# A change to a kernel

A Trainium2 kernel in raw Bass. Each change is traced through the code before it is run; then its result is given, and at the end why.

## The inputs

From the reference program:

~~~python
kernel_name = 'mk_gnn_preln_d4_gnn_r8_570dd1'
~~~

The reference program's inputs, by name, type and shape:

~~~text
x: float32 [6250, 64]
src: int32 [206250]
dst: int32 [206250]
edge_attr_32: float32 [206250, 32]
edge_attr_64: float32 [206250, 64]
L0_gnn_beta: float32 [1]
L1_gnn_eps: float32 [1]
L1_gnn_W1: float32 [64, 128]
L1_gnn_b1: float32 [128]
L1_gnn_gamma1: float32 [128]
L1_gnn_beta1: float32 [128]
L1_gnn_W2: float32 [128, 64]
L1_gnn_b2: float32 [64]
L1_gnn_gamma2: float32 [64]
L1_gnn_beta2: float32 [64]
L2_gnn_W_e: float32 [160, 64]
L2_gnn_b_e: float32 [64]
L2_gnn_W_v: float32 [128, 64]
L2_gnn_b_v: float32 [64]
~~~

## The kernel

This version passes the check below. Parts that the changes do not touch are left out, as marked.

~~~python
import numpy as np
import concourse.bass as bass
from concourse import mybir
from contextlib import ExitStack
F32 = mybir.dt.float32
I32 = mybir.dt.int32
I16 = mybir.dt.int16
F16 = mybir.dt.float16
ALU = mybir.AluOpType
ACT = mybir.ActivationFunctionType
AX = mybir.AxisListType
N, E, D = 6250, 206250, 64
D_EDGE = 32
P = 128
NT = -(-N // P)
NPAD = P * NT
NROWS = NPAD + P
G = 14
C = -(-E // (P * G))
NS = 4
GROUPS = C // NS
T = C * G
EC = G * P
W = 64
NO_NODE = 16384
MAX_PASSES = N // W + 1
BIG = 1.0e30
LN_EPS = BN_EPS = 1e-5
ROW0 = D + 2
ST0 = 2 * D + 3
S_DEN, S_MAX, S_EA, S_DEG = D, D + 1, D + 2, 2 * D + 2
NQ = -(-NPAD // 512)
PAIRS = T // 2
CP = G // 2
PW = 12
PH = PW // 2
CR = 4
CU = 4
CW = W + PW
NB = 224
SPLIT = 2.0 ** 11
assert C % NS == 0 and NS % 2 == 0 and N + W <= NROWS and G % 2 == 0 and NPAD % (2 * NB) == 0
assert C % CU == 0 and CU * CP % CR == 0 and CU % 2 == 0 and CR + 3 <= CP
def gnn_layers(nc, x_in, src_c, dst_c, dst_r, ea32_t, ea64_c, beta, eps, w1, b1, gamma1, beta1,
               w2, b2, gamma2, beta2, w_e, b_e, w_v, b_v, out):
    ctx = ExitStack()
    with ctx:
        def sb(name, shape, dt=F32):
            return ctx.enter_context(nc.sbuf_tensor(name, shape, dt))
        def ps(name, shape):
            return ctx.enter_context(nc.psum_tensor(name, shape, F32))
        def sem(name):
            return ctx.enter_context(nc.semaphore(name))
        def dram(name, shape, dt=F32):
            return nc.dram_tensor(name, shape, dt, kind="Internal").ap()
# ... lines 56 to 89 left out
        iota_col = sb("iota_col", [P, 2])
        base0 = sb("base0", [1, C], I32)
        base = sb("base", [1, C], I32)
        spans = sb("spans", [P, C, 2])
        stat = sb("stat", [P, 8])
        stat2 = sb("stat2", [P, 2 * CP])
        passes = sb("passes", [1, 2], I32)
        idx = sb("idx", [P, NS, G], I32)
        g = sb("g", [P, NS, G, ROW0])
        onehot = sb("onehot", [P, 2, G, W])
        weighted = sb("weighted", [P, G, W])
        product = sb("product", [P, G, W])
        edge_space = sb("edge_space", [P, 4 * EC])
        lhs = edge_space[0:W + D_EDGE, 0:2 * EC].rearrange("w (s e) -> w s e", s=2)
        off_window = edge_space[0:W, 2 * EC:4 * EC].rearrange("w (s e) -> w s e", s=2)
        drow = sb("drow", [W, 2, EC], I16)
        ea = sb("ea", [P, 2, G, D + 1])
        win = sb("win", [W + D_EDGE, 2, D])
        sc = sb("sc", [P, 2, 4, G])
        st_in = sb("st_in", [W, ST0])
        st_out = sb("st_out", [W, ST0])
        mrg = sb("mrg", [W, 2, 8])
        rel16 = weighted[:, :, :].rearrange("p g w -> p (g w)").bitcast(I16)[:, 0:EC]
        key, key_next, src_row = hT[:, 0:T], hT[:, T:2 * T], hT[:, 2 * T:3 * T]
        pair_min, pair_max = h_flat[:, 0:PAIRS + 2], h_flat[0:1, PAIRS + 2:2 * PAIRS + 2]
        offset = h_flat[0:1, 2 * PAIRS + 2:3 * PAIRS + 2].bitcast(I32)
        quotient, dst, place = (edge_space[:, i * T:(i + 1) * T] for i in range(3))
        iota_wide, offset_f = edge_space[:, 3 * T:3 * T + PW * NT], edge_space[0:1, 3 * T + 600:3 * T + 600 + PAIRS]
        one16 = tmp[:, :, :].rearrange("p t f -> p (t f)").bitcast(F16)
        iota16 = one16[:, 0:PW * NT]
        hot_dst = one16[:, 600:600 + 2 * CR * PW * NT].rearrange("p (s n) -> p s n", s=2 * CR)
        iota_tiles = edge_space[:, 0:P * G // 2].bitcast(F16).rearrange("p (n g) -> p n g", g=G)
        hot_next = edge_space[:, T:T + NT * G].bitcast(F16).rearrange("p (s n g) -> p s n g", s=2, g=G)
        hot_src = arena[:, 3840:3840 + P * G].bitcast(F16).rearrange("p (s n g) -> p s n g", s=2, g=G)
        src_row16 = hT[:, 3 * T:3 * T + PAIRS + CP].bitcast(F16)
        key_next16 = edge_space[:, 6300:6300 + PAIRS + CP].bitcast(F16)
        chunk_counts = [arena[:, i * 1920:i * 1920 + CW * NT // 2].bitcast(F16) for i in range(2)]
        parts = g[:, :, :, :].rearrange("p s g f -> p (s g f)").bitcast(F16)[:, 0:NT * 2 * D] \
            .rearrange("p (t f) -> p t f", f=2 * D)
        blocks = [space.bitcast(F16).rearrange("p (w a) -> p w a", a=NT)
                  for space in (arena[:, 0:NB * NT // 2], edge_space[:, 0:NB * NT // 2])]
        ps_x = ps("ps_x", [P, 16, W])
        ps_t = ps("ps_t", [P, 16, P])
        ps_ab = ps("ps_ab", [P, 2, 512])
        ps_a, ps_b = ps_ab[:, 0, :], ps_ab[:, 1, :]
        turned = ps_t[:, :, :].rearrange("p a b -> p (a b)")[:, 0:G * W].rearrange("p (g w) -> p g w", w=W)
        pair_banks = [ps_t[:, 0:8, :].rearrange("p (b x) c -> p b (x c)", b=2),
                      ps_t[:, 8:16, :].rearrange("p (b x) c -> p b (x c)", b=2),
                      ps_x[:, :, :].rearrange("p (b x) c -> p b (x c)", b=2), ps_ab[:, :, :]]
        banks = [ps_t[:, 4 * i:4 * i + 4, :].rearrange("p a b -> p (a b)") for i in range(4)]
        def iota_rows():
            return iota_row[:, 1, :].rearrange("p (o w) -> p o w", o=1).to_broadcast([P, G, W])
        def per_edge(a):
            return a.rearrange("p (g o) -> p g o", o=1).to_broadcast([P, G, W])
        def per_node(a):
            return a.rearrange("p (t o) -> p t o", o=1).to_broadcast([P, NT, D])
        def node_rows(table, width):
            return table[0:NPAD, 0:width].rearrange("(p t) f -> p t f", t=NT)
# ... lines 148 to 162 left out
        def bump(which, ins, by=1):
            ins.then_inc(which, by)
            counts[which.name] = counts.get(which.name, 0) + by
            return counts.get(which.name, 0)
        def at(which):
            return counts.get(which.name, 0)
        def link(eng, ins):
            eng.wait_ge(s_vec, bump(s_vec, ins))
# ... lines 171 to 173 left out
                def load(dst, src):
                    bump(s_load, sp.dma_start(dst, src), 16)
# ... lines 176 to 198 left out
            def _(pool):
                pool.memset(ident[:, :], 0.0).then_inc(s_pool, 1)
                pool.wait_ge(s_pool, 1)
                pool.affine_select(out=ident[:, :], in_=ident[:, :], compare_op=ALU.not_equal, fill=1.0,
                                   base=0, pattern=[[-1, P]], channel_multiplier=1).then_inc(s_pool, 1)
                pool.iota(iota_row[:, 0, :], pattern=[[1, W]], base=0, channel_multiplier=0,
                          allow_small_or_imprecise_dtypes=True).then_inc(s_pool, 1)
                pool.iota(iota_col[:, 0:1], pattern=[[0, 1]], base=0, channel_multiplier=1,
                          allow_small_or_imprecise_dtypes=True).then_inc(s_pool, 1)
                pool.wait_ge(s_pool, 4)
            @block.vector
            def _(dve):
                dve.memset(ea[:, :, :, D:D + 1], 1.0)
                dve.memset(wsd_sb[D:D + 1, 0:D], 0.0)
                link(dve, dve.memset(tmp[:, :, :], 0.0))
                dve.wait_ge(s_load, at(s_load))
# ... lines 215 to 264 left out
            def _(dve):
                link(dve, dve.memset(arena[:, :], 0.0))
                link(dve, dve.memset(state[:, :, S_MAX:S_MAX + 1], -BIG))
                counts["zeroed"] = at(s_vec)
            @block.sync
            def _(sp):
                sp.wait_ge(s_vec, counts["zeroed"])
                bump(s_store, sp.dma_start(node_rows(state0, ST0), state), 16)
                bump(s_store, sp.dma_start(state0[NPAD:NROWS, :], state[:, 0, :]), 16)
                bump(s_store, sp.dma_start(edge_counts[:, N * NT:NPAD * NT],
                                           tmp[:, :, :].rearrange("p t f -> p (t f)").bitcast(F16)
                                           [:, 0:(NPAD - N) * NT]), 16)
                for table in sums + win_rows:
                    bump(s_store, sp.dma_start(node_rows(table, D), tmp[:, :, :]), 16)
                    bump(s_store, sp.dma_start(table[NPAD:NROWS, :], tmp[:, 0, :]), 16)
                sp.wait_ge(s_store, at(s_store))
        def layernorm_relu():
            mean, var = col[:, 0, :], col[:, 1, :]
            with nc.Block() as block:
                @block.vector
                def _(dve):
                    link(dve, dve.tensor_reduce(mean, x[:, :, :], AX.X, ALU.add))
                    link(dve, dve.tensor_scalar(mean, mean, 1.0 / D, None, ALU.mult))
                    link(dve, dve.tensor_tensor(h[:, :, :], x[:, :, :], per_node(mean), ALU.subtract))
                    link(dve, dve.tensor_tensor(tmp[:, :, :], h[:, :, :], h[:, :, :], ALU.mult))
                    link(dve, dve.tensor_reduce(var, tmp[:, :, :], AX.X, ALU.add))
                    link(dve, dve.tensor_scalar(var, var, 1.0 / D, LN_EPS, ALU.mult, ALU.add))
                    counts["variance"] = at(s_vec)
                    dve.wait_ge(s_act, at(s_act) + 1)
                    link(dve, dve.reciprocal(var, var))
                    link(dve, dve.tensor_tensor(h[:, :, :], h[:, :, :], per_node(var), ALU.mult))
                    link(dve, dve.tensor_scalar(h[:, :, :], h[:, :, :], 0.0, None, ALU.max))
                @block.scalar
                def _(act):
                    act.wait_ge(s_vec, counts["variance"])
                    bump(s_act, act.activation(var, var, ACT.Sqrt))
        def transpose_nodes(rows, width, to):
# ... lines 302 to 304 left out
            with nc.Block() as block:
                @block.tensor
                def _(pe):
                    for n, t0 in enumerate(starts):
                        if n >= 2:
                            pe.wait_ge(s_vec, done + n - 1)
                        for t in range(t0, min(t0 + 4, NT)):
                            last = pe.transpose(banks[n % 2][0:width, (t - t0) * P:(t - t0 + 1) * P],
                                                rows[:, t, :], ident[:, :])
                        bump(s_pe, last)
                @block.vector
                def _(dve):
                    for n, t0 in enumerate(starts):
                        dve.wait_ge(s_pe, first + n + 1)
                        k = min(4, NT - t0)
                        bump(s_vec, dve.tensor_copy(
                            by_node[:, t0:t0 + k, :],
                            banks[n % 2][0:width, 0:k * P].rearrange("f (t p) -> f t p", t=k)))
                    dve.wait_ge(s_vec, at(s_vec))
        def project(weights, rows_in, to, bias, gamma, shift, width, stats):
            pe0, act0 = at(s_pe), at(s_act)
            mv, scale = bna[0:width, 0:2], bna[0:width, 2:3]
            with nc.Block() as block:
                @block.tensor
                def _(pe):
                    for q in range(NQ):
                        n = min(512, NPAD - 512 * q)
                        if q >= 2:
                            pe.wait_ge(s_act, act0 + q - 1)
                        bump(s_pe, pe.matmul(banks[q % 2][0:width, 0:n], weights,
                                             rows_in[:, 512 * q:512 * q + n], start=True, stop=True))
                @block.scalar
                def _(act):
                    for q in range(NQ):
                        n = min(512, NPAD - 512 * q)
                        act.wait_ge(s_pe, pe0 + q + 1)
                        bump(s_act, act.activation(to[:, 512 * q:512 * q + n], banks[q % 2][0:width, 0:n],
                                                   ACT.Identity, bias=bias))
                @block.vector
                def _(dve):
                    for q in range(NQ):
                        n = min(512, N - 512 * q)
                        dve.wait_ge(s_act, act0 + q + 1)
                        link(dve, dve.bn_stats(stats[0:width, q, :], to[:, 512 * q:512 * q + n]))
                    link(dve, dve.bn_aggr(mv, stats[0:width, :, :].rearrange("p q s -> p (q s)")))
                    link(dve, dve.tensor_scalar(scale, mv[:, 1:2], BN_EPS, None, ALU.add))
                    counts["variance"] = at(s_vec)
            with nc.Block() as block:
                @block.vector
                def _(dve):
                    dve.wait_ge(s_act, at(s_act) + 1)
                    link(dve, dve.reciprocal(scale, scale))
                    link(dve, dve.tensor_tensor(scale, scale, gamma, ALU.mult))
                    link(dve, dve.tensor_tensor(bna[0:width, 3:4], mv[:, 0:1], scale, ALU.mult))
                    link(dve, dve.tensor_tensor(bna[0:width, 4:5], shift, bna[0:width, 3:4], ALU.subtract))
                    counts["affine"] = at(s_vec)
                @block.scalar
                def _(act):
                    bump(s_act, act.activation(scale, scale, ACT.Sqrt))
                    act.wait_ge(s_vec, counts["affine"])
                    bump(s_act, act.activation(to, to, ACT.Relu, scale=scale, bias=bna[0:width, 4:5]))
                    act.wait_ge(s_act, at(s_act))
        def store_rows(pairs):
            with nc.Block() as block:
                @block.sync
                def _(sp):
                    for table, rows in pairs:
                        bump(s_store, sp.dma_start(table, rows), 16)
                    sp.wait_ge(s_store, at(s_store))
        def load_rows(rows, table):
            with nc.Block() as block:
                @block.sync
                def _(sp):
                    bump(s_load, sp.dma_start(rows, table), 16)
                    sp.wait_ge(s_load, at(s_load))
        e = {name: sem("e_" + name) for name in (
            "idx", "gathering", "rows0", "rows1", "rows2", "rows3", "loading", "rel0", "rel1", "attr0", "attr1",
            "win0", "win1", "hot", "columns", "dst", "product", "dot", "score", "spreading", "spread",
            "reducing", "top", "minus_top", "p", "turning", "turned", "weighted", "summed", "attr_summed",
            "state", "new_top", "pair", "scales", "scaled", "merged", "stored")}
        START = {"hot": 2, "dst": 2, "summed": 4, "attr_summed": 2, "turned": 2, "weighted": 1,
                 "merged": 1, "score": 1, "product": 1}
        def done(name, k):
            return k + 1 + START.get(name, 0)
        def start_counts(eng, *names):
            for name in names:
                eng.sem_inc(e[name], START[name])
        def start_windows():
            with nc.Block() as block:
                @block.vector
                def _(dve):
                    bump(s_vec, dve.tensor_copy(base[:, :], base0[:, :]))
                    bump(s_vec, dve.tensor_copy(iota_row[:, 1, :], iota_row[:, 0, :]))
                    link(dve, dve.tensor_copy(iota_col[:, 1:2], iota_col[:, 0:1]))
        def next_windows():
            with nc.Block() as block:
                @block.vector
                def _(dve):
                    dve.tensor_scalar(base[:, :], base[:, :], float(W), float(N), ALU.add, ALU.min)
                    dve.tensor_scalar(iota_row[:, 1, :], iota_row[:, 1, :], float(W), None, ALU.add)
                    dve.tensor_scalar(iota_col[:, 1:2], iota_col[:, 1:2], float(W), None, ALU.add)
        def over_windows(one_pass):
            start_windows()
            n = nc.values_load(passes[0:1, 1:2], min_val=1, max_val=MAX_PASSES)
            with nc.Fori(0, n):
                nc.gpsimd.dma_reset()
                nc.all_engine_barrier()
                for s in e.values():
                    nc.sync.sem_clear(s)
                nc.all_engine_barrier()
                one_pass()
                next_windows()
        def gather_chunks(pool, table, width):
            with pool.Fori(0, GROUPS) as i:
                for j in range(NS):
                    k = i * NS + j
                    pool.wait_ge(e["summed"], done("summed", k - NS))
                    pool.tensor_copy(idx[:, j, :], src_sb[:, bass.ds(k * G, G)]).then_inc(e["idx"], 1)
                    pool.wait_ge(e["idx"], k + 1)
                    pool.sem_inc(e["gathering"], 1)
                    for t in range(G):
                        pool.indirect_dma_start(
# ... lines 427 to 431 left out
        def window_of(eng, k):
            return eng.value_load(base[0:1, bass.ds(k, 1)], min_val=0, max_val=N)
        def attention_pass():
            def loads(i, j):
                return i * (NS * 8) + j // 2 * 16 + 16
            def over_chunks(eng, step):
                with eng.Fori(0, GROUPS - 1) as i:
                    for j in range(NS):
                        step(i, j, True)
                for j in range(NS):
                    step(GROUPS - 1, j, j < NS - 1)
            with nc.Block() as block:
                @block.gpsimd
                def _(pool):
                    gather_chunks(pool, h0_rows, ROW0)
                @block.sync
                def _(sp):
                    def load_destinations(k, s):
                        sp.wait_ge(e["hot"], done("hot", k - 2))
                        sp.sem_inc(e["loading"], 1)
                        sp.dma_start(drow[:, s, :], rel_rows[bass.ds(k, 1), :]
                                     .to_broadcast([W, EC])).then_inc(e[f"rel{s}"], 16)
                    def load_window(k, s):
                        window = window_of(sp, k)
                        sp.wait_ge(e["dst"], done("dst", k - 2))
                        sp.sem_inc(e["loading"], 1)
                        sp.dma_start(win[0:W, s, :], win_rows[0][bass.ds(window, W), :]
                                     ).then_inc(e[f"win{s}"], 16)
                    def load_attributes(k, s):
                        sp.wait_ge(e["attr_summed"], done("attr_summed", k - 2))
                        sp.sem_inc(e["loading"], 1)
                        sp.dma_start(ea[:, s, :, 0:D], ea64_c[bass.ds(k, 1), :, :, :]
                                     .rearrange("o p g f -> (o p) g f")).then_inc(e[f"attr{s}"], 16)
                    def step(i, j, more):
                        k, s = i * NS + j, j % 2
                        rows = state0[bass.ds(window_of(sp, k), W), :]
                        sp.dma_start(st_in[:, :], rows).then_inc(e["state"], 16)
                        if not (type(i) is int and j >= NS - 3):
                            load_destinations(k + 3, 1 - s)
                            load_window(k + 3, 1 - s)
                        if not (type(i) is int and j >= NS - 2):
                            load_attributes(k + 2, s)
                        sp.wait_ge(e["merged"], done("merged", k))
                        sp.sem_inc(e["loading"], 1)
                        sp.dma_start(rows, st_out[:, :]).then_inc(e["stored"], 16)
                        sp.wait_ge(e["stored"], k * 16 + 16)
                        sp.sem_inc(e["loading"], 1)
                    for k in range(2):
                        load_destinations(k, k)
# ... lines 481 to 484 left out
                    over_chunks(sp, step)
                @block.tensor
                def _(pe):
                    start_counts(pe, "dst", "summed", "attr_summed", "turned")
                    def spread_rows(i, j):
                        k, s = i * NS + j, j % 2
                        pe.wait_ge(e["hot"], done("hot", k))
                        pe.wait_ge(e[f"win{s}"], loads(i, j))
                        pe.wait_ge(e["product"], done("product", k - 1))
                        for t in range(G):
                            last = pe.matmul(ps_x[:, t, :], lhs[0:W, s, t * P:(t + 1) * P],
                                             win[0:W, s, :], start=True, stop=True)
                        last.then_inc(e["dst"], 1)
                    def spread_scores(i, j):
                        k, s = i * NS + j, j % 2
                        pe.wait_ge(e["weighted"], done("weighted", k - 1))
                        pe.wait_ge(e["score"], done("score", k))
                        pe.sem_inc(e["spreading"], 1)
                        for t in range(G):
                            last = pe.transpose(ps_t[0:W, t, :], sc[:, s, 0, t:t + 1].to_broadcast([P, W]),
                                                ident[:, :])
                        last.then_inc(e["spread"], 1)
                    def step(i, j, more):
                        k, s = i * NS + j, j % 2
                        pe.wait_ge(e["p"], k + 1)
                        pe.sem_inc(e["turning"], 1)
                        for t in range(G):
                            last = pe.transpose(turned[:, t, :], off_window[:, s, t * P:(t + 1) * P],
                                                ident[0:W, 0:W])
                        last.then_inc(e["turned"], 1)
                        if more:
                            spread_rows(i + (j + 1) // NS, (j + 1) % NS)
                        pe.wait_ge(e["merged"], done("merged", k - 1))
                        pe.wait_ge(e["weighted"], done("weighted", k))
                        for t in range(G):
                            last = pe.matmul(ps_a[0:W, 0:D + 1], weighted[:, t, :], g[:, j, t, 0:D + 1],
                                             start=(t == 0), stop=(t == G - 1))
                        last.then_inc(e["summed"], 1)
                        if more:
                            spread_scores(i + (j + 1) // NS, (j + 1) % NS)
                        pe.wait_ge(e["columns"], k + 1)
                        pe.wait_ge(e[f"attr{s}"], loads(i, j))
                        for t in range(G):
                            last = pe.matmul(ps_b[0:W, 0:D + 1], onehot[:, s, t, :], ea[:, s, t, :],
                                             start=(t == 0), stop=(t == G - 1))
                        last.then_inc(e["attr_summed"], 1)
                    spread_rows(0, 0)
                    spread_scores(0, 0)
                    over_chunks(pe, step)
                @block.vector
                def _(dve):
                    start_counts(dve, "hot", "merged", "score", "product")
                    def one_hots(i, j):
                        k, s = i * NS + j, j % 2
                        dve.wait_ge(e["turned"], done("turned", k - 2))
                        dve.wait_ge(e[f"rel{s}"], loads(i, j))
                        dve.tensor_scalar(lhs[0:W, s, :], drow[:, s, :], iota_col[0:W, 1:2], None,
                                          ALU.is_equal)
                        dve.tensor_scalar(off_window[:, s, :], drow[:, s, :], iota_col[0:W, 1:2], -2.0 * BIG,
                                          ALU.not_equal, ALU.mult).then_inc(e["hot"], 1)
                    def scores(i, j):
                        k, s = i * NS + j, j % 2
                        dve.wait_ge(e[f"rows{j}"], i * (16 * G) + 16 * G)
                        dve.wait_ge(e["dst"], done("dst", k))
                        dve.tensor_tensor(product[:, :, :], g[:, j, :, 0:D], ps_x[:, 0:G, :],
                                          ALU.mult).then_inc(e["product"], 1)
                        dve.wait_ge(e["product"], done("product", k))
                        dve.tensor_reduce(sc[:, s, 1, :], product[:, :, :], AX.X, ALU.add
                                          ).then_inc(e["dot"], 1)
                        dve.wait_ge(e["dot"], k + 1)
                        dve.scalar_tensor_tensor(sc[:, s, 0, :], sc[:, s, 1, :], par[:, 6:7],
                                                 g[:, j, :, D + 1], ALU.mult, ALU.mult
                                                 ).then_inc(e["score"], 1)
                    def maxima(i, j):
                        k, s = i * NS + j, j % 2
                        dve.wait_ge(e["spread"], k + 1)
                        dve.sem_inc(e["reducing"], 1)
                        dve.tensor_tensor_reduce(
                            out=off_window[:, s, :].rearrange("w (g p) -> w g p", p=P),
                            in0=ps_t[0:W, 0:G, :],
                            in1=off_window[:, s, :].rearrange("w (g p) -> w g p", p=P),
                            scale=1.0, scalar=-BIG, op0=ALU.add, op1=ALU.max,
                            accum_out=mrg[:, s, 0:1]).then_inc(e["top"], 1)
                        dve.wait_ge(e["top"], k + 1)
                        dve.tensor_scalar(mrg[:, s, 6:7], mrg[:, s, 0:1], -1.0, None, ALU.mult
                                          ).then_inc(e["minus_top"], 1)
                    def step(i, j, more):
                        k, s = i * NS + j, j % 2
                        dve.wait_ge(e["attr_summed"], done("attr_summed", k - 2))
                        dve.tensor_tensor(onehot[:, s, :, :], per_edge(dcol[:, bass.ds(k * G, G)]),
                                          iota_rows(), ALU.is_equal).then_inc(e["columns"], 1)
                        if more and not (type(i) is int and j == NS - 2):
                            one_hots(i + (j + 2) // NS, (j + 2) % NS)
                        if more:
                            scores(i + (j + 1) // NS, (j + 1) % NS)
                        dve.wait_ge(e["state"], k * 16 + 16)
                        dve.tensor_tensor(mrg[:, s, 1:2], mrg[:, s, 0:1], st_in[:, S_MAX:S_MAX + 1],
                                          ALU.max).then_inc(e["new_top"], 1)
                        dve.wait_ge(e["new_top"], k + 1)
                        dve.tensor_tensor(mrg[:, s, 2:3], st_in[:, S_MAX:S_MAX + 1], mrg[:, s, 1:2],
                                          ALU.subtract)
                        dve.tensor_tensor(mrg[:, s, 3:4], mrg[:, s, 0:1], mrg[:, s, 1:2],
                                          ALU.subtract).then_inc(e["pair"], 1)
                        dve.wait_ge(e["scales"], k + 1)
                        dve.tensor_scalar(st_out[:, 0:D + 1], st_in[:, 0:D + 1], mrg[:, s, 4:5], None,
                                          ALU.mult).then_inc(e["scaled"], 1)
                        dve.tensor_copy(st_out[:, S_MAX:S_MAX + 1], mrg[:, s, 1:2])
                        dve.wait_ge(e["summed"], done("summed", k))
                        dve.wait_ge(e["scaled"], k + 1)
                        dve.scalar_tensor_tensor(st_out[:, 0:D + 1], ps_a[0:W, 0:D + 1], mrg[:, s, 5:6],
                                                 st_out[:, 0:D + 1], ALU.mult, ALU.add)
                        if more:
                            maxima(i + (j + 1) // NS, (j + 1) % NS)
                        dve.wait_ge(e["attr_summed"], done("attr_summed", k))
                        dve.tensor_tensor(st_out[:, S_EA:ST0], st_in[:, S_EA:ST0],
                                          ps_b[0:W, 0:D + 1], ALU.add).then_inc(e["merged"], 1)
                    one_hots(0, 0)
                    one_hots(0, 1)
                    scores(0, 0)
                    maxima(0, 0)
                    over_chunks(dve, step)
                @block.scalar
                def _(act):
                    start_counts(act, "weighted")
                    with act.Fori(0, GROUPS) as i:
                        for j in range(NS):
                            k, s = i * NS + j, j % 2
                            act.wait_ge(e["minus_top"], k + 1)
                            act.activation(off_window[:, s, :], off_window[:, s, :], ACT.Exp,
                                           bias=mrg[:, s, 6:7]).then_inc(e["p"], 1)
                            act.wait_ge(e["summed"], done("summed", k - 1))
                            act.wait_ge(e["turned"], done("turned", k))
                            act.activation(weighted[:, :, :], turned, ACT.Copy).then_inc(e["weighted"], 1)
                            act.wait_ge(e["pair"], k + 1)
                            act.activation(mrg[:, s, 4:6], mrg[:, s, 2:4], ACT.Exp).then_inc(e["scales"], 1)
        def is_dense(eng):
            return eng.value_load(dense[0:1, 0:1], min_val=0, max_val=1)
        def sum_pass(table, total):
            with nc.Block() as block:
                @block.gpsimd
                def _(pool):
                    with pool.If(is_dense(pool) == 0):
                        gather_chunks(pool, table, D)
                @block.tensor
                def _(pe):
                    with pe.If(is_dense(pe) == 0):
                        start_counts(pe, "summed")
                        with pe.Fori(0, GROUPS) as i:
                            for j in range(NS):
                                k = i * NS + j
                                pe.wait_ge(e["hot"], done("hot", k))
                                pe.wait_ge(e[f"rows{j}"], i * (16 * G) + 16 * G)
                                pe.wait_ge(e["merged"], done("merged", k - 1))
                                for t in range(G):
                                    last = pe.matmul(ps_a[0:W, 0:D], onehot[:, j % 2, t, :], g[:, j, t, 0:D],
                                                     start=(t == 0), stop=(t == G - 1))
                                last.then_inc(e["summed"], 1)
                @block.vector
                def _(dve):
                    with dve.If(is_dense(dve) == 0):
                        start_counts(dve, "hot", "merged")
                        with dve.Fori(0, GROUPS) as i:
                            for j in range(NS):
                                k = i * NS + j
                                dve.wait_ge(e["summed"], done("summed", k - 1))
                                dve.tensor_tensor(onehot[:, j % 2, :, :], per_edge(dcol[:, bass.ds(k * G, G)]),
                                                  iota_rows(), ALU.is_equal).then_inc(e["hot"], 1)
                                dve.wait_ge(e["state"], k * 16 + 16)
                                dve.wait_ge(e["summed"], done("summed", k))
                                dve.tensor_tensor(st_out[:, 0:D], st_in[:, 0:D], ps_a[0:W, 0:D],
                                                  ALU.add).then_inc(e["merged"], 1)
                @block.scalar
                def _(act):
                    with act.If(is_dense(act) == 0):
                        with act.Fori(0, GROUPS) as i:
                            for j in range(NS):
                                add_window(act, total, i * NS + j)
        def add_window(act, total, k):
            rows = total[bass.ds(window_of(act, k), W), :]
            act.dma_start(st_in[:, 0:D], rows).then_inc(e["state"], 16)
            act.wait_ge(e["merged"], done("merged", k))
            act.dma_start(rows, st_out[:, 0:D]).then_inc(e["stored"], 16)
            act.wait_ge(e["stored"], k * 16 + 16)
        def message_pass():
            with nc.Block() as block:
                @block.gpsimd
                def _(pool):
                    gather_chunks(pool, h_rows[1], D)
                @block.sync
                def _(sp):
                    with sp.Fori(0, GROUPS) as i:
                        for j in range(NS):
                            k = i * NS + j
                            window = window_of(sp, k)
                            sp.wait_ge(e["hot"], done("hot", k - 2))
                            sp.sem_inc(e["loading"], 1)
                            sp.dma_start(drow[:, j % 2, :], rel_rows[bass.ds(k, 1), :]
                                         .to_broadcast([W, EC])).then_inc(e[f"rel{j % 2}"], 16)
                            sp.wait_ge(e["dst"], done("dst", k - 2))
                            sp.sem_inc(e["loading"], 1)
                            sp.dma_start(lhs[W:W + D_EDGE, j % 2, :], ea32_t[:, bass.ds(k * EC, EC)]
                                         ).then_inc(e[f"attr{j % 2}"], 16)
# ... lines 687 to 689 left out
                def _(pe):
                    start_counts(pe, "dst", "summed")
                    with pe.Fori(0, GROUPS) as i:
                        for j in range(NS):
# ... lines 694 to 704 left out
                            for t in range(G):
                                last = pe.matmul(ps_a[0:W, 0:D], onehot[:, j % 2, t, :], weighted[:, t, :],
                                                 start=(t == 0), stop=(t == G - 1))
                            last.then_inc(e["summed"], 1)
                @block.vector
                def _(dve):
                    start_counts(dve, "hot", "merged", "score")
                    with dve.Fori(0, GROUPS) as i:
                        for j in range(NS):
                            k = i * NS + j
                            dve.wait_ge(e["summed"], done("summed", k - 1))
                            dve.tensor_tensor(onehot[:, j % 2, :, :], per_edge(dcol[:, bass.ds(k * G, G)]),
                                              iota_rows(), ALU.is_equal)
# ... lines 718 to 722 left out
                            dve.tensor_tensor(weighted[:, :, :], g[:, j, :, 0:D], ps_x[:, 0:G, :],
                                              ALU.add).then_inc(e["score"], 1)
                            dve.wait_ge(e["state"], k * 16 + 16)
                            dve.wait_ge(e["summed"], done("summed", k))
                            dve.tensor_tensor(st_out[:, 0:D], st_in[:, 0:D], ps_a[0:W, 0:D],
                                              ALU.add).then_inc(e["merged"], 1)
                @block.scalar
                def _(act):
                    with act.Fori(0, GROUPS) as i:
                        for j in range(NS):
                            k = i * NS + j
                            rows = sums[1][bass.ds(window_of(act, k), W), :]
                            act.dma_start(st_in[:, 0:D], rows).then_inc(e["state"], 16)
                            act.wait_ge(e["score"], done("score", k))
                            act.activation(weighted[:, :, :], weighted[:, :, :], ACT.Relu
                                           ).then_inc(e["p"], 1)
                            act.wait_ge(e["merged"], done("merged", k))
                            act.dma_start(rows, st_out[:, 0:D]).then_inc(e["stored"], 16)
                            act.wait_ge(e["stored"], k * 16 + 16)
        with nc.Block() as block:
            @block.gpsimd
            def _(pool):
                pool.iota(iota_wide, pattern=[[1, PW * NT]], base=0, channel_multiplier=0,
                          allow_small_or_imprecise_dtypes=True).then_inc(s_pool, 1)
# ... lines 747 to 750 left out
                def test(place, left, right, most):
                    n = left.shape[-1]
                    link(dve, dve.tensor_tensor(offset_f[:, 0:n], left, right, ALU.subtract))
                    link(dve, dve.tensor_reduce(tests[:, place:place + 1], offset_f[:, 0:n], AX.X, ALU.max))
                    link(dve, dve.tensor_scalar(tests[:, place:place + 1], tests[:, place:place + 1],
                                                float(most), None, ALU.subtract))
# ... lines 757 to 799 left out
            def _(dve):
                link(dve, dve.memset(arena[:, 0:3840 + 2 * CP * P], 0.0))
                link(dve, dve.memset(edge_space[:, T:T + NT * G], 0.0))
                link(dve, dve.tensor_copy(iota_tiles, iota16[:, 0:P].rearrange("p (n o) -> p n o", o=1)
                                          .to_broadcast([P, P, G])))
                link(dve, dve.memset(src_row16[:, T:T + G], -1.0))
                link(dve, dve.memset(key_next16[:, T:T + G], -1.0))
# ... lines 807 to 809 left out
                def tile_hots(to, keys, first):
                    n = to.shape[1]
                    dve.tensor_tensor(to, iota_tiles[:, first:first + n, :],
                                      keys.rearrange("p (o g) -> p o g", o=1).to_broadcast([P, n, G]),
                                      ALU.is_equal)
                def source_hots(v, start, first):
                    tile_hots(hot_src[:, v, first:first + P // 2, :], src_row16[:, bass.ds(start, G)], first)
                def next_hots(v, start):
                    tile_hots(hot_next[:, v, :, :], key_next16[:, bass.ds(start, G)], 0)
# ... lines 819 to 873 left out
            def _(sp):
                with sp.Fori(0, C // CU) as i:
                    for u in range(CU):
                        c = i * CU + u
                        window = sp.value_load(base0[0:1, bass.ds(c, 1)], min_val=0, max_val=N)
                        sp.wait_ge(c_copied, c * CP + (CP + CR))
                        sp.wait_ge(c_stored, c * 16 + 32)
                        sp.dma_start(edge_counts[:, bass.ds(window * NT, W * NT)],
                                     chunk_counts[u % 2][:, 0:W * NT]).then_inc(c_stored, 16)
                sp.wait_ge(c_stored, C * 16 + 32)
# ... lines 884 to 894 left out
                def _(sp):
                    with sp.If(is_dense(sp) == 1):
                        with sp.Fori(0, n_blocks // 2) as i:
                            for s in range(2):
                                sp.wait_ge(d_product, i * 2 + (blocks_done + s + 1))
                                sp.sem_inc(d_fetched, 1)
                                sp.dma_start(blocks[s].rearrange("p w a -> p (w a)"),
                                             edge_counts[:, bass.ds(i * (2 * NB * NT) + s * NB * NT, NB * NT)]
                                             ).then_inc(d_loaded[s], 16)
# ... lines 904 to 919 left out
                def _(pe):
                    with pe.If(is_dense(pe) == 1):
                        pe.sem_inc(d_product, 2)
                        pe.wait_ge(d_parts, parts0 + 1)
                        with pe.Fori(0, n_blocks // 2) as i:
                            for s in range(2):
                                pe.wait_ge(d_loaded[s], i * 16 + (loads0 + 16))
                                pe.wait_ge(d_copied, i * 2 + (copied0 + s + 1))
                                for a in range(NT):
                                    last = pe.matmul(banks[s][:, 0:NB], parts[:, a, :], blocks[s][:, :, a],
                                                     start=(a == 0), stop=(a == NT - 1))
                                last.then_inc(d_product, 1)
                @block.scalar
                def _(act):
                    with act.If(is_dense(act) == 1):
                        act.sem_inc(d_copied, 2)
# ... lines 936 to 940 left out
                def _(pe):
                    with pe.If(is_dense(pe) == 1):
                        for n, t0 in enumerate(starts):
                            if n >= 2:
                                pe.wait_ge(d_added, added_done + n - 1)
                            for t in range(t0, min(t0 + 8, NT)):
                                last = pe.matmul(banks[n % 2][:, (t - t0) * D:(t - t0 + 1) * D],
                                                 by_node[:, t, :], halves[:, :], start=True, stop=True)
                            last.then_inc(d_rows, 1)
                @block.vector
                def _(dve):
                    with dve.If(is_dense(dve) == 1):
                        for n, t0 in enumerate(starts):
                            dve.wait_ge(d_rows, rows_done + n + 1)
                            k = min(8, NT - t0)
                            dve.tensor_copy(sums_rows[:, t0:t0 + k, :], banks[n % 2][:, 0:k * D]
                                            .rearrange("p (t f) -> p t f", f=D)).then_inc(d_added, 1)
                        dve.wait_ge(d_added, added_done + len(starts))
# ... lines 959 to 964 left out
                def _(sp):
                    with sp.If(is_dense(sp) == 0):
                        sp.dma_start(sums_rows, node_rows(total, D)).then_inc(d_gathered, 16)
                        sp.wait_ge(d_gathered, at(d_gathered) + 16)
# ... lines 969 to 974 left out
            def _(dve):
                link(dve, dve.tensor_tensor(tmp[:, :, :], h[:, :, :], h[:, :, :], ALU.mult))
                link(dve, dve.tensor_reduce(norm, tmp[:, :, :], AX.X, ALU.add))
                counts["squares"] = at(s_vec)
                link(dve, dve.tensor_copy(state[:, :, 0:D], h[:, :, :]))
                link(dve, dve.memset(state[:, :, D:D + 1], 1.0))
                dve.wait_ge(s_act, at(s_act) + 1)
                link(dve, dve.tensor_scalar(norm, norm, 1e-12, None, ALU.max))
                link(dve, dve.reciprocal(inv, norm))
                link(dve, dve.tensor_copy(state[:, :, D + 1:D + 2], col[:, 1, :].rearrange("p (t o) -> p t o", o=1)))
                link(dve, dve.tensor_tensor(tmp[:, :, :], h[:, :, :], per_node(inv), ALU.mult))
            @block.scalar
            def _(act):
                act.wait_ge(s_vec, counts["squares"])
                bump(s_act, act.activation(norm, norm, ACT.Sqrt))
# ... lines 990 to 995 left out
            def _(dve):
                link(dve, dve.tensor_scalar(norm, state[:, :, S_DEN], 1.2e-38, None, ALU.max))
                link(dve, dve.reciprocal(inv, norm))
                link(dve, dve.tensor_tensor(tmp[:, :, :], state[:, :, 0:D], per_node(inv), ALU.mult))
                link(dve, dve.tensor_tensor(x[:, :, :], x[:, :, :], tmp[:, :, :], ALU.add))
                link(dve, dve.tensor_scalar(degree, state[:, :, S_DEG], 1.0, None, ALU.max))
                link(dve, dve.reciprocal(degree, degree))
# ... lines 1003 to 1005 left out
            def _(dve):
                link(dve, dve.tensor_copy(tmp[:, :, :], state[:, :, S_EA:S_EA + D]))
# ... lines 1008 to 1010 left out
            def _(dve):
                link(dve, dve.tensor_tensor(tmp[:, :, :], tmp[:, :, :], neighbours, ALU.add))
                link(dve, dve.tensor_tensor(tmp[:, :, :], tmp[:, :, :], per_node(degree), ALU.mult))
                link(dve, dve.tensor_scalar(stat[:, 5:6], par[:, 7:8], 1.0, None, ALU.add))
                link(dve, dve.scalar_tensor_tensor(tmp[:, :, :], h[:, :, :], stat[:, 5:6], tmp[:, :, :],
                                                   ALU.mult, ALU.add))
# ... lines 1017 to 1024 left out
            def _(pe):
                for n, t0 in enumerate(starts):
                    if n >= 2:
                        pe.wait_ge(s_vec, vec0 + n - 1)
                    for t in range(t0, min(t0 + 8, NT)):
                        last = pe.transpose(banks[n % 2][:, (t - t0) * D:(t - t0 + 1) * D], by_node[:, t, :],
                                            ident[0:D, 0:D])
                    bump(s_pe, last)
            @block.vector
            def _(dve):
                for n, t0 in enumerate(starts):
                    dve.wait_ge(s_pe, pe0 + n + 1)
                    k = min(8, NT - t0)
                    bump(s_vec, dve.tensor_tensor(
                        x[:, t0:t0 + k, :], x[:, t0:t0 + k, :],
                        banks[n % 2][:, 0:k * D].rearrange("p (t f) -> p t f", f=D), ALU.add))
                dve.wait_ge(s_vec, at(s_vec))
# ... lines 1042 to 1049 left out
            def _(pe):
                pe.wait_ge(s_vec, vec0 + 1)
                for n, t0 in enumerate(starts):
                    if n >= 2:
                        pe.wait_ge(s_vec, vec0 + n)
                    for t in range(t0, min(t0 + 4, NT)):
                        last = pe.matmul(banks[n % 2][:, (t - t0) * P:(t - t0 + 1) * P], hT_nodes[:, t, :],
                                         wsd_sb[:, :], start=True, stop=True)
                    bump(s_pe, last)
            @block.vector
            def _(dve):
                bump(s_vec, dve.memset(hT[D:D + 1, :], 1.0))
                for n, t0 in enumerate(starts):
                    dve.wait_ge(s_pe, pe0 + n + 1)
                    k = min(4, NT - t0)
                    bump(s_vec, dve.tensor_copy(
                        pq[:, t0:t0 + k, :], banks[n % 2][:, 0:k * P].rearrange("p (t f) -> p t f", f=P)))
                dve.wait_ge(s_vec, at(s_vec))
# ... lines 1068 to 1072 left out
            def _(dve):
                link(dve, dve.tensor_tensor(cat[:, :, 0:D], tmp[:, :, :], per_node(degree), ALU.mult))
                link(dve, dve.tensor_copy(cat[:, :, D:2 * D], h[:, :, :]))
# ... lines 1076 to 1081 left out
            def _(pe):
                for n, t0 in enumerate(starts):
                    if n >= 2:
                        pe.wait_ge(s_vec, vec0 + n - 1)
                    for t in range(t0, min(t0 + 8, NT)):
                        last = pe.matmul(banks[n % 2][:, (t - t0) * D:(t - t0 + 1) * D], cat_nodes[:, t, :],
                                         wv_sb[:, :], start=True, stop=True)
                    bump(s_pe, last)
            @block.vector
            def _(dve):
                for n, t0 in enumerate(starts):
                    dve.wait_ge(s_pe, pe0 + n + 1)
                    k = min(8, NT - t0)
                    bump(s_vec, dve.tensor_tensor(
                        tmp[:, t0:t0 + k, :], banks[n % 2][:, 0:k * D].rearrange("p (t f) -> p t f", f=D),
                        bv_sb[:, :].rearrange("p (o f) -> p o f", o=1).to_broadcast([P, k, D]), ALU.add))
                dve.wait_ge(s_vec, at(s_vec))
                link(dve, dve.scalar_tensor_tensor(x[:, :, :], tmp[:, :, :], 0.0, x[:, :, :], ALU.max, ALU.add))
# ... lines 1100 to 1103 left out
            def _(dve):
                link(dve, dve.tensor_tensor(x[:, :, :], x[:, :, :], neighbours, ALU.add))
                counts["x"] = at(s_vec)
            @block.sync
            def _(sp):
                sp.wait_ge(s_vec, counts["x"])
                bump(s_store, sp.dma_start(out.rearrange("(p t) f -> p t f", t=NT), x[:, :, :]), 16)
                sp.wait_ge(s_store, at(s_store))
def kernel(**inputs):
    import concourse.bacc as bacc
    from concourse.bass_utils import run_bass_kernel_spmd
    arrays = lay_out(inputs)
    nc = bacc.Bacc("TRN2", target_bir_lowering=False, num_devices=1)
    args = [nc.dram_tensor(name, a.shape, mybir.dt.from_np(a.dtype), kind="ExternalInput").ap()
            for name, a in arrays.items()]
    out = nc.dram_tensor("out", (NPAD, D), F32, kind="ExternalOutput").ap()
    gnn_layers(nc, *args, out)
    r = run_bass_kernel_spmd(nc, [arrays], core_ids=[0])
    return r.results[0]["out"][0:N]
# ... lines 1123 to 1125 left out
    def edges(v, fill=0):
        return np.concatenate([v, np.full((pad, *v.shape[1:]), fill, v.dtype)])
# ... lines 1128 to 1142 left out
~~~

## The check

Each version is built for the chip and then run in the instruction-level simulator with its race detector on. The run must end, and the outputs must be finite and agree with the reference within bounds. A version can fail by a data race, a semaphore race, a deadlock, NaN or inf, wrong values, a read of memory that it has not written, or a refusal by the build. The simulator fills memory that was never written with NaN and refuses most reads of bytes that still belong to an earlier tile. The race detector takes semaphore waits and drains, with what follows from them, as order. Queue order serves between TensorE's matmuls and transposes, except in the row-tile case below; on another engine it does not order a compute instruction's write after an earlier compute instruction's read, whatever the distance. It also counts as data races, when nothing orders them, two engines on one PSUM bank and 32-partition quadrant, reads included; two matmuls from different row tiles of one tiling mode into one bank and quadrant; and two Pool instructions in which different Q7 cores both read or both write the same 16 partitions, the cores being counted from each operand's start partition. A wait on an engine's compute instruction covers its earlier compute instructions. Most reads of SBUF or PSUM bytes last written under another tensor's name are refused, padding included.

## Change 1, to the kernel above

~~~diff
--- before.py
+++ after.py
@@ -17,6 +17,7 @@
 NROWS = NPAD + P
 G = 14
 C = -(-E // (P * G))
+PART = 8
 NS = 4
 GROUPS = C // NS
 T = C * G
@@ -380,7 +381,7 @@
         e = {name: sem("e_" + name) for name in (
             "idx", "gathering", "rows0", "rows1", "rows2", "rows3", "loading", "rel0", "rel1", "attr0", "attr1",
             "win0", "win1", "hot", "columns", "dst", "product", "dot", "score", "spreading", "spread",
-            "reducing", "top", "minus_top", "p", "turning", "turned", "weighted", "summed", "attr_summed",
+            "reducing", "part_top", "top", "minus_top", "p", "turning", "turned", "weighted", "summed", "attr_summed",
             "state", "new_top", "pair", "scales", "scaled", "merged", "stored")}
         START = {"hot": 2, "dst": 2, "summed": 4, "attr_summed": 2, "turned": 2, "weighted": 1,
                  "merged": 1, "score": 1, "product": 1}
@@ -503,12 +504,14 @@
                         for t in range(G):
                             last = pe.transpose(ps_t[0:W, t, :], sc[:, s, 0, t:t + 1].to_broadcast([P, W]),
                                                 ident[:, :])
-                        last.then_inc(e["spread"], 1)
+                            if t + 1 in (PART, G):
+                                last.then_inc(e["spread"], 1)
                     def step(i, j, more):
                         k, s = i * NS + j, j % 2
-                        pe.wait_ge(e["p"], k + 1)
-                        pe.sem_inc(e["turning"], 1)
                         for t in range(G):
+                            if t in (0, PART):
+                                pe.wait_ge(e["p"], k * 2 + (1 if t == 0 else 2))
+                                pe.sem_inc(e["turning"], 1)
                             last = pe.transpose(turned[:, t, :], off_window[:, s, t * P:(t + 1) * P],
                                                 ident[0:W, 0:W])
                         last.then_inc(e["turned"], 1)
@@ -557,14 +560,17 @@
                                                  ).then_inc(e["score"], 1)
                     def maxima(i, j):
                         k, s = i * NS + j, j % 2
-                        dve.wait_ge(e["spread"], k + 1)
-                        dve.sem_inc(e["reducing"], 1)
-                        dve.tensor_tensor_reduce(
-                            out=off_window[:, s, :].rearrange("w (g p) -> w g p", p=P),
-                            in0=ps_t[0:W, 0:G, :],
-                            in1=off_window[:, s, :].rearrange("w (g p) -> w g p", p=P),
-                            scale=1.0, scalar=-BIG, op0=ALU.add, op1=ALU.max,
-                            accum_out=mrg[:, s, 0:1]).then_inc(e["top"], 1)
+                        for n, (t0, t1) in enumerate(((0, PART), (PART, G))):
+                            part = off_window[:, s, t0 * P:t1 * P].rearrange("w (g p) -> w g p", p=P)
+                            dve.wait_ge(e["spread"], k * 2 + (n + 1))
+                            if n == 1:
+                                dve.wait_ge(e["part_top"], k + 1)
+                            dve.sem_inc(e["reducing"], 1)
+                            dve.tensor_tensor_reduce(
+                                out=part, in0=ps_t[0:W, t0:t1, :], in1=part, scale=1.0,
+                                scalar=-BIG if n == 0 else mrg[:, s, 7:8], op0=ALU.add, op1=ALU.max,
+                                accum_out=mrg[:, s, 7:8] if n == 0 else mrg[:, s, 0:1]
+                            ).then_inc(e["part_top"] if n == 0 else e["top"], 1)
                         dve.wait_ge(e["top"], k + 1)
                         dve.tensor_scalar(mrg[:, s, 6:7], mrg[:, s, 0:1], -1.0, None, ALU.mult
                                           ).then_inc(e["minus_top"], 1)
@@ -610,8 +616,9 @@
                         for j in range(NS):
                             k, s = i * NS + j, j % 2
                             act.wait_ge(e["minus_top"], k + 1)
-                            act.activation(off_window[:, s, :], off_window[:, s, :], ACT.Exp,
-                                           bias=mrg[:, s, 6:7]).then_inc(e["p"], 1)
+                            for t0, t1 in ((0, PART), (PART, G)):
+                                part = off_window[:, s, t0 * P:t1 * P]
+                                act.activation(part, part, ACT.Exp, bias=mrg[:, s, 6:7]).then_inc(e["p"], 1)
                             act.wait_ge(e["summed"], done("summed", k - 1))
                             act.wait_ge(e["turned"], done("turned", k))
                             act.activation(weighted[:, :, :], turned, ACT.Copy).then_inc(e["weighted"], 1)
~~~

### Trace

**1. Hunks in order.**
- `PART = 8` is a new constant.
- Semaphore `part_top` joins the dict `e`.
- `spread_scores`: `spread` is incremented after t = 7 and t = 13, writing `ps_t`.
- Tensor `step`: `p` is waited on before t = 0 and t = 8, with `turning` incremented each time. It reads `off_window` and writes `turned`.
- `maxima`: two `tensor_tensor_reduce` calls over groups 0..7 and 8..13. New column `mrg[:, s, 7:8]` is used, and new waits are on `spread` and `part_top`.
- Scalar: two `Exp` activations, each incrementing `p`.

**2. PSUM geometry.** `ps_x` is 16·64·4 = 4096 bytes (2 banks), `ps_t` is 16·128·4 = 8192 bytes (4 banks), and `ps_ab` is 4096 bytes (2 banks), 8 banks in all. In `ps_t` one t takes 512 bytes, so t 0..3 is its bank 0, 4..7 bank 1, 8..11 bank 2 and 12..13 bank 3. `PART = 8` cuts exactly at byte 4096. `turned` is the first 14·64·4 = 3584 bytes: t 0..7 fill bank 0 and t 8..13 lie in bank 1.

**3. Does Vector read a bank that TensorE still writes?** The first reduce waits `spread >= k*2 + 1`, met by the increment on t = 7. From then TensorE writes t 8..13, banks 2 and 3, while Vector reads banks 0 and 1. The PSUM page of the Trainium skill makes collisions a matter of bank and quadrant, and different banks run clean. The second reduce waits `k*2 + 2`, from t = 13. TensorE then goes on to `ps_b`, in `ps_ab`, and next to `turned`, behind `p`. No shared bank appears.

**4. Counts of `spread`.** k = 0: values 1 and 2, waits 1 and 2. k = 57: after 57 chunks the value is 114, waits 115 and 116. k = 115 (C = ceil(206250/1792) = 116): waits 231 and 232, total 232. All increments come from TensorE, whose matmuls complete in program order, so no other increment can meet a wait. `maxima` is the only printed waiter in this pass.

**5. Counts of `p`.** Scalar gives 2k+1 after groups 0..7 and 2k+2 after 8..13. TensorE waits `k * 2 + 1` at t = 0 and `k * 2 + 2` at t = 8: 1 and 2 first, 115 and 116 at k = 57, 231 and 232 at the end. The message pass also increments `p`, but one pass clears every semaphore in `e` between barriers, and that pass's functions are not edited. Its waits are left out in part; they pair with its own single increment.

**6. Can TensorE overwrite `ps_t` while Vector still reduces it?** `turned` is written after `p >= 2k+1`. That increment follows `act.wait_ge(e["minus_top"], k + 1)`, and `minus_top` follows `dve.wait_ge(e["top"], k + 1)`, where `top` belongs to the second reduce. The wait on `top` covers the first reduce too. Both reads have ended before the first transpose into bank 0.

**7. Can TensorE write `turned` while Scalar uses PSUM?** The second `Exp` may run alongside transposes t 0..7. Its input, output and bias are SBUF: `off_window[:, s, 1024:1792]` and `mrg`. The transposes read `off_window` columns 0..1023. The ranges are disjoint. Scalar's next PSUM access, the copy of `turned`, waits `turned` at k + 3 (START 2), which needs the last transpose. In the other direction, `spread_scores` for chunk k+1 waits `weighted` at `done("weighted", k)`, so the copy has ended before `ps_t` is written again.

**8. Reuse of `off_window` slot s.** Chunk k+2's `one_hots` waits `done("turned", k)`. That increment sits on transpose t = 13, after both `p` waits, so both activations and all TensorE reads are behind it. The new halves leave no access outside that chain. The read of `off_window` by the reduce follows its write through `hot`, then `dst`, then Vector's wait in `scores`.

**9. New column 7 of `mrg`.** The shape is `[W, 2, 8]`, so index 7 is the last valid one; the printed code uses columns 0 to 6. At k = 0, s = 0, the first reduce writes `mrg[:, 0, 7:8]` as its accumulator and increments `part_top` to 1. The second waits `part_top >= 1` and then reads it. The skill's VectorE page says a same-engine statistic used as the next scalar is stale without a semaphore, and that wait is exactly there. The increment comes from the instruction that also outputs the accumulator. At k = 57 the wait is 58, at k = 115 it is 116.

**10. Write after read on that column.** Slot 0's column 7 is next written at k = 2. The read at k = 0 ends with `top` = 1, and Vector waits `top >= 1` before the negation at k = 0. The order comes from a semaphore rather than from the queue.

**11. Value of the maximum.** Part one gives max(-BIG, groups 0..7). Part two starts from that and takes groups 8..13, giving the maximum over all 14, the same number in any grouping, since max does not round. The one question is whether the `scalar` operand seeds only the reduction. If it also clamped `out`, the old `-BIG` would have hidden that, since only masked entries near -2e30 lie below it. The operand sits beside `accum_out` in the shape of a reduction seed, and the skill does not say more of this instruction. Nothing printed shows a clamp.

**12. Operand legality.** The scalar is a `[64, 1]` fp32 SBUF pointer from partition 0. `in0` is PSUM and `in1` SBUF, so only one tensor comes from PSUM, and all start in quadrant 0. The skill permits a `[P, 1]` scalar read per partition. Whether this builder method takes an access pattern there is not shown by printed lines. Shapes agree: `[64, 8, 128]` and `[64, 6, 128]` for `part`, `in0` and the output. Output equals `in1` in place, as the old call also did with full width.

**13. Bias reuse.** `mrg[:, s, 6:7]` is read by both activations. Its next write, at k + 2, follows `one_hots` of k + 2 behind `turned` of k, which followed `p >= 2k+2`. Both reads are covered.

**14. Progress.** TensorE's `spread_scores(k+1)` needs `weighted` of k and `score` of k + 1; Vector posts `score` before `maxima(k+1)`. Scalar posts `weighted` of k after `turned` of k, and TensorE posts that before asking for anything of k + 1. The `part_top` wait names an instruction already ahead of it on Vector. At the last chunk `more` is false and no `spread` is owed. No cycle forms.

**15. Semaphore supply.** The dict grows from 37 to 38 names. `part_top` is in `e`, so the loop `for s in e.values()` clears it between barriers on each pass. `turning` and `reducing` now rise twice per chunk, to 232, and no printed line waits on them.

**16. Weighing.** The riskiest new access is the read of `mrg[:, s, 7:8]` as the second reduce's scalar; `dve.wait_ge(e["part_top"], k + 1)` closes it. The bank split is closed by t = 8 starting at byte 4096. What remains is builder acceptance of a pointer scalar and its meaning as seed, with no line against either. The forecast is that the version passes.

Verdict before the run: it passes the check (chance of passing: 87 in 100).

### Result

The version passed the check.

## Why change 1 passed

A near version failed with a data race:

~~~text
PsumBankConflict: PSUM bank conflict (core 0): DVE READ(ps_t) and the earlier PE WRITE(ps_t) both use PSUM bank 3, partitions 0-31, and nothing orders them: the earlier instruction is PE instruction #4894 and engine DVE is only synchronized with PE instructions through #4893.
Prior Instruction I-3042 :  PE Matmult out=[dt.float32@ps_t_set+896:[[2048, 64], [1, 128]]] in=[dt.float32@ident_set:[[128, 128], [1, 128]], dt.float32@sc_set+7:[[112, 128], [0, 64]]] start_tensor_calc=True stop_tensor_calc=True is_transpose=True tile_size=(128, 64) tile_position=(0, 0) 
[cut]
~~~

From that version to this one (the hunks that bear on the fault; 3 others are left out):

~~~diff
--- before.py
+++ after.py
@@ -18,5 +18,5 @@
 G = 14
 C = -(-E // (P * G))
-HALF = G // 2
+PART = 8
 NS = 4
 GROUPS = C // NS
@@ -505,11 +505,11 @@
                             last = pe.transpose(ps_t[0:W, t, :], sc[:, s, 0, t:t + 1].to_broadcast([P, W]),
                                                 ident[:, :])
-                            if t % HALF == HALF - 1:
+                            if t + 1 in (PART, G):
                                 last.then_inc(e["spread"], 1)
                     def step(i, j, more):
                         k, s = i * NS + j, j % 2
                         for t in range(G):
-                            if t % HALF == 0:
-                                pe.wait_ge(e["p"], k * 2 + (t // HALF + 1))
+                            if t in (0, PART):
+                                pe.wait_ge(e["p"], k * 2 + (1 if t == 0 else 2))
                                 pe.sem_inc(e["turning"], 1)
                             last = pe.transpose(turned[:, t, :], off_window[:, s, t * P:(t + 1) * P],
@@ -561,16 +561,15 @@
                     def maxima(i, j):
                         k, s = i * NS + j, j % 2
-                        for n in range(2):
-                            part = off_window[:, s, n * HALF * P:(n + 1) * HALF * P] \
-                                .rearrange("w (g p) -> w g p", p=P)
+                        for n, (t0, t1) in enumerate(((0, PART), (PART, G))):
+                            part = off_window[:, s, t0 * P:t1 * P].rearrange("w (g p) -> w g p", p=P)
                             dve.wait_ge(e["spread"], k * 2 + (n + 1))
+                            if n == 1:
+                                dve.wait_ge(e["part_top"], k + 1)
                             dve.sem_inc(e["reducing"], 1)
                             dve.tensor_tensor_reduce(
-                                out=part, in0=ps_t[0:W, n * HALF:(n + 1) * HALF, :], in1=part,
-                                scale=1.0, scalar=-BIG, op0=ALU.add, op1=ALU.max,
-                                accum_out=mrg[:, s, 8 + n:9 + n]).then_inc(e["half_top"], 1)
-                        dve.wait_ge(e["half_top"], k * 2 + 2)
-                        dve.tensor_tensor(mrg[:, s, 0:1], mrg[:, s, 8:9], mrg[:, s, 9:10], ALU.max
-                                          ).then_inc(e["top"], 1)
+                                out=part, in0=ps_t[0:W, t0:t1, :], in1=part, scale=1.0,
+                                scalar=-BIG if n == 0 else mrg[:, s, 7:8], op0=ALU.add, op1=ALU.max,
+                                accum_out=mrg[:, s, 7:8] if n == 0 else mrg[:, s, 0:1]
+                            ).then_inc(e["part_top"] if n == 0 else e["top"], 1)
                         dve.wait_ge(e["top"], k + 1)
                         dve.tensor_scalar(mrg[:, s, 6:7], mrg[:, s, 0:1], -1.0, None, ALU.mult
~~~

The easiest place to break was the split of `ps_t` between TensorE, which still writes it, and Vector, which already reads it. One `t` takes 128 fp32, 512 bytes, so four fill a bank. `PART = 8`, with `if t + 1 in (PART, G)`, lets the first reduce start only after t = 7. It reads t 0..7, the tensor's first two banks, while TensorE writes t 8..13 in the other two.

The near version cut at `HALF = G // 2`, which is 7, and incremented `spread` after t = 6. Its first reduce read t 0..6, whose last three share a bank with t = 7. The message shows this: the PE write starts at `ps_t_set+896`, and 896 / 128 = 7, and DVE is synchronised only through the instruction just before. Bank 3 is the second of `ps_t` if `ps_x` takes banks 0 and 1. The DVE instruction is cut off; it is likely the first `tensor_tensor_reduce`.

The deciding rule, two engines on one bank and quadrant, is in the message, and the Trainium skill's PSUM page has it too. The new accumulator column is held separately by `dve.wait_ge(e["part_top"], k + 1)`; no run shows it removed (not run).

The trace in hindsight. The forecast was right. Steps 2 and 3 decided it: t = 8 starts at byte 8 · 512 = 4096, a bank boundary, and the first `spread` increment comes after t = 7. The counts hold on recount: 116 chunks, 232 increments of `spread` and of `p`, 38 names in `e`.

Step 5 rested partly on left-out lines for the message pass's waits on `p`. Steps 11 and 12 left two doubts, whether `scalar` only seeds the reduction and whether the builder takes a pointer there. The pass settles both for the builder and the simulator, not for the chip.

To carry over. When a PSUM tile's production is split so that another engine reads the first part early, compute the byte of the cut and check that it falls on a 2 KiB bank boundary; disjoint columns are not enough.
